# A change to a kernel

A Trainium2 kernel in raw Bass. Each change is traced through the code before it is run; then its result is given, and at the end why.

## The inputs

From the reference program:

~~~python
kernel_name = 'mk_hybrid_d4_jaxref_r8_c36e2b'
~~~

The reference program's inputs, by name, type and shape:

~~~text
L0_attn_a_hidden_states: float32 [2, 1024, 128]
L0_attn_a_Wq: float32 [128, 128]
L0_attn_a_Wk: float32 [128, 128]
L0_attn_a_Wv: float32 [128, 128]
L0_attn_a_Wb: float32 [4, 128]
L0_attn_a_conv_q_w: float32 [128, 4]
L0_attn_a_conv_k_w: float32 [128, 4]
L0_attn_a_conv_v_w: float32 [128, 4]
L0_attn_a_fir_short_filt: float32 [4, 32, 5]
L0_attn_a_fir_long_filt: float32 [4, 32, 64]
L0_attn_a_gate_W1: float32 [128, 144]
L0_attn_a_gate_b1: float32 [128]
L0_attn_a_gate_W2: float32 [4, 128]
L0_attn_a_gate_b2: float32 [4]
L0_attn_a_gate_copy_bias: float32 [4]
L0_attn_a_gate_log_temp: float32 [4]
L0_attn_a_o_norm_w: float32 [32]
L0_attn_a_Wo: float32 [128, 128]
L0_attn_b_W_in: float32 [512, 128]
L0_attn_b_conv_w: float32 [256, 4]
L0_attn_b_conv_b: float32 [256]
L0_attn_b_W_x: float32 [40, 256]
L0_attn_b_W_dt: float32 [256, 8]
L0_attn_b_b_dt: float32 [256]
L0_attn_b_A_log: float32 [256, 16]
L0_attn_b_D: float32 [256]
L0_attn_b_W_out: float32 [128, 256]
L0_ffn_ln_g: float32 [128]
L0_ffn_ln_b: float32 [128]
L0_ffn_abel_w: float32 [128, 128]
L0_ffn_abel_b: float32 [128]
L0_ffn_gate_w_moe: float32 [128, 8]
L0_ffn_gate_b_moe: float32 [8]
L0_ffn_w1: float32 [8, 128, 512]
L0_ffn_b1: float32 [8, 512]
L0_ffn_w2: float32 [8, 512, 128]
L0_ffn_b2: float32 [8, 128]
L0_ffn_gens: float32 [3, 128, 128]
L0_ffn_mix_w: float32 [256, 1]
L0_ffn_mix_b: float32 [1]
L1_attn_a_Wq: float32 [128, 128]
L1_attn_a_Wk: float32 [128, 128]
L1_attn_a_Wv: float32 [128, 128]
L1_attn_a_Wo: float32 [128, 128]
L1_attn_b_w_qk: float32 [128, 128]
L1_attn_b_w_v: float32 [128, 128]
L1_attn_b_w_out: float32 [128, 128]
L1_attn_b_b_out: float32 [128]
L1_attn_b_rotations: float32 [16, 8, 4]
L1_ffn_w1_w: float32 [512, 128]
L1_ffn_w1_s: float32 [512]
L1_ffn_w2_w: float32 [512, 128]
L1_ffn_w2_s: float32 [512]
L1_ffn_h1_w: float32 [512, 512]
L1_ffn_h1_s: float32 [512]
L1_ffn_h2_w: float32 [512, 512]
L1_ffn_h2_s: float32 [512]
L1_ffn_w3_w: float32 [128, 512]
L1_ffn_w3_s: float32 [128]
L2_attn_a_mu0: float32 [128]
L2_attn_a_W_x0: float32 [160, 128]
L2_attn_a_W_x2: float32 [128, 160]
L2_attn_a_x_bias: float32 [5, 128]
L2_attn_a_W_r: float32 [64, 128]
L2_attn_a_W_w1: float32 [64, 128]
L2_attn_a_W_w2: float32 [64, 64]
L2_attn_a_b_w2: float32 [64]
L2_attn_a_W_k: float32 [64, 128]
L2_attn_a_W_v: float32 [128, 128]
L2_attn_a_W_g: float32 [128, 128]
L2_attn_a_bonus: float32 [4, 16]
L2_attn_a_gn_weight: float32 [128]
L2_attn_a_gn_bias: float32 [128]
L2_attn_a_W_o: float32 [128, 128]
L2_attn_b_WQ: float32 [128, 128]
L2_attn_b_WK: float32 [128, 128]
L2_attn_b_WV: float32 [128, 128]
L2_ffn_router_w: float32 [128, 16]
L2_ffn_wg_r: float32 [16, 128, 32]
L2_ffn_wu_r: float32 [16, 128, 32]
L2_ffn_wd_r: float32 [16, 32, 128]
L2_ffn_wg_s: float32 [2, 128, 64]
L2_ffn_wu_s: float32 [2, 128, 64]
L2_ffn_wd_s: float32 [2, 64, 128]
L3_attn_a_queries_weight: float32 [128, 128]
L3_attn_b_Wq: float32 [128, 128]
L3_attn_b_bq: float32 [128]
L3_attn_b_Wk: float32 [128, 128]
L3_attn_b_bk: float32 [128]
L3_attn_b_Wv: float32 [128, 128]
L3_attn_b_bv: float32 [128]
L3_attn_b_Wo: float32 [128, 128]
L3_attn_b_bo: float32 [128]
L3_ffn_Wg: float32 [128, 8]
L3_ffn_W1: float32 [8, 128, 512]
L3_ffn_b1: float32 [8, 512]
L3_ffn_W2: float32 [8, 512, 128]
L3_ffn_b2: float32 [8, 128]
~~~

## The kernel

This version passes the check below. Parts that the changes do not touch are left out, as marked.

~~~python
from contextlib import ExitStack, contextmanager
import numpy as np
import concourse.bass as bass
from concourse import mybir
F32 = mybir.dt.float32
BF16 = mybir.dt.bfloat16
U32 = mybir.dt.uint32
ALU = mybir.AluOpType
ACT = mybir.ActivationFunctionType
AX = mybir.AxisListType
P = 128
D = 128
BATCH = 2
SEQ = 1024
NTOK = BATCH * SEQ
# ... lines 16 to 49 left out
def blk(i, n=BLK):
    return slice(i * n, (i + 1) * n)
# ... lines 52 to 63 left out
    nc, PS = k.nc, k.PS
# ... lines 65 to 68 left out
            def _(pool):
                beside(pool, Link(pool, pool_own))
        @block.tensor
        def _(pe):
            def center(b):
                nc.tensor.matmul(PS[:, b, :], k.center_mat[:, :], src[:, blk(b)], start=True, stop=True).then_inc(centered, 1)
            def variance(b):
                pe.wait_ge(squared, b + 1)
                nc.tensor.matmul(PS[:, 4 + b, :], k.mean_mat[:, :], sq[:, blk(b)], start=True, stop=True).then_inc(var_ready, 1)
            center(0)
            center(1)
            variance(0)
            center(2)
            variance(1)
            center(3)
            variance(2)
            variance(3)
# ... lines 86 to 107 left out
        def _(dve):
            for b in range(NBLK):
                dve.wait_ge(root_done, b + 1)
                nc.vector.tensor_tensor(dst[:, blk(b)], PS[:, b, :], rstd[:, blk(b)], ALU.mult).then_inc(scaled, 1)
def layernorm_twice(k, src, once, twice, gain, shift, beside=None):
    nc, PS = k.nc, k.PS
# ... lines 114 to 118 left out
            def _(pool):
                beside(pool, Link(pool, pool_own))
# ... lines 121 to 204 left out
            def _(pe):
                for t in range(NTILE):
                    mm = nc.tensor.matmul(k.PS[:, 0, t * E:(t + 1) * E], k.XN[:, blk(t, P)], router, start=True, stop=True)
                mm.then_inc(logits_ready, 1)
                pe.wait_ge(oh_done, 1)
                for q in range(kinds):
                    for b in range(NBLK):
                        if q:
                            pe.wait_ge(copied, (q - 1) * NBLK + b + 1)
                        for j in range(BLK // P):
                            mm = nc.tensor.transpose(k.PS[0:E, 1 + b, blk(j, P)], OH[:, q, 4 * b + j, :], k.ident[:, :])
                        mm.then_inc(turned, 1)
            @block.scalar
            def _(act):
                act.wait_ge(shifted, 1)
                if mode == "softmax2":
                    nc.scalar.activation(SC[:, 3, :], SC[:, 0, :], ACT.Sigmoid)
                    nc.scalar.activation(SC[:, 2, :], SC[:, 0, :], ACT.Sigmoid, scale=-1.0).then_inc(exp_done, 1)
                else:
                    nc.scalar.activation(SC[:, 1, :], SC[:, 0, :], ACT.Exp)
                    nc.scalar.activation(EX[:, :, :], EX[:, :, :], ACT.Exp).then_inc(exp_done, 1)
# ... lines 226 to 284 left out
def l3_ffn(k):
    nc, PS, W = k.nc, k.PS, k.W
# ... lines 287 to 289 left out
    with ExitStack() as st:
# ... lines 291 to 328 left out
        with stage(nc, "cleared", "logits_ready", "shifted", "exp_done", "picked", "ranked", "counted", "in_tile", "in_place", "named", "numbered", "found", "placed", "turned", "rows_copied",
# ... lines 330 to 336 left out
            def _(sp):
                for b in range(NBLK):
                    sp.wait_ge(rows_copied, b + 1)
                    sp.dma_start(x_rows[blk(b), :].rearrange("(t p) d -> p t d", p=P), XT[:, TB * b:TB * b + TB, :]).then_inc(rows_stored, 16)
                if fresh:
                    for q in range(2):
                        sp.dma_start(y_rows[blk(q, NTOK), :].rearrange("(t p) d -> p t d", p=P), YG[:, q, :, :]).then_inc(cleared, 16)
                sp.wait_ge(filled, fill_base + 16 * TILES)
                for b in range(NBLK):
                    for q in range(2):
                        sp.dma_start(YG[:, q, TB * b:TB * b + TB, :], y_rows[q * NTOK + b * BLK:q * NTOK + (b + 1) * BLK, :].rearrange("(t p) d -> p t d", p=P)).then_inc(back[b], 16)
            @block.gpsimd
            def _(pool):
# ... lines 350 to 353 left out
                def fill(e):
# ... lines 355 to 537 left out
def expm_product(k):
    nc, PS, g = k.nc, k.PS, k.W["L0_ffn_gens"]
# ... lines 540 to 543 left out
    with ExitStack() as st:
        def sb(n):
            return k.sbuf(st, n, [P, 2, 3, P], F32)
        G2, G4 = sb("ex_g2"), sb("ex_g4")
# ... lines 548 to 589 left out
            def _(act):
                for s in range(2):
                    act.wait_ge(g2_ready, s + 1)
                    nc.scalar.activation(G2[:, s, :, :], triple(s), ACT.Identity).then_inc(g2_copied, 1)
                for s in range(2):
                    act.wait_ge(g4_ready, s + 1)
                    nc.scalar.activation(G4[:, s, :, :], triple(2 + s), ACT.Identity).then_inc(g4_copied, 1)
                for i in range(SQ - 1):
                    act.wait_ge(square_ready, 2 * i + 2)
                    nc.scalar.activation(T[(i + 1) % 2][:, 1, :, :], triple(2 + 2 * i + 1), ACT.Identity).then_inc(square_copied, 1)
# ... lines 600 to 634 left out
def l0_ffn(k):
    nc, PS, W = k.nc, k.PS, k.W
# ... lines 637 to 645 left out
    with ExitStack() as st:
# ... lines 647 to 655 left out
        FIRST, COUNT, FULL = sb("mr_first", [P, E]), sb("mr_count", [P, E]), sb("mr_full", [P, E, NTILE])
# ... lines 657 to 695 left out
        with stage(nc, "logits_ready", "parted", "gated", "picked", "ranked", "counted", "in_tile", "in_place", "named", "numbered", "found", "placed", "stepped", "turned", "rows_copied",
# ... lines 697 to 703 left out
            def _(sp):
                for b in range(NBLK):
                    sp.wait_ge(rows_copied, b + 1)
                    sp.dma_start(x_rows[blk(b), :].rearrange("(t p) d -> p t d", p=P), XT[:, TB * b:TB * b + TB, :]).then_inc(rows_stored, 16)
                sp.wait_ge(filled, fill_base + 16 * TILES)
                for b in range(NBLK):
                    for q in range(2):
                        sp.dma_start(YG[:, q, TB * b:TB * b + TB, :], y_rows[q * NTOK + b * BLK:q * NTOK + (b + 1) * BLK, :].rearrange("(t p) d -> p t d", p=P)).then_inc(back[b], 16)
            @block.gpsimd
            def _(pool):
                def fetch(n):
                    pool.indirect_dma_start(out=XS[:, n, :], out_offset=None, in_=x_rows[:, :], in_offset=bass.IndirectOffsetOnAxis(ap=FROM[:, n:n + 1], axis=0)).then_inc(fetched[n % RINGS], 16)
                def fill(n):
# ... lines 717 to 727 left out
            def _(pe):
# ... lines 729 to 748 left out
                def output(n, step):
# ... lines 750 to 756 left out
                    mm.then_inc(y_ready, 1)
# ... lines 758 to 832 left out
            def _(act):
# ... lines 834 to 848 left out
                for n in range(TILES):
                    step = nc.values_load(STEPS[0:1, 1, n:n + 1], engines=[mybir.EngineType.Activation], min_val=0, max_val=(E - 1) * C, skip_runtime_bounds_check_because=within)
                    if n >= 3:
                        act.wait_ge(y_ready, n - 2)
# ... lines 853 to 868 left out
            def _(dve):
                own = Link(dve, own_d)
                def place(q):
# ... lines 872 to 877 left out
                    nc.vector.tensor_tensor(INTILE[:, q, :, :], NUMBERS[:, :].unsqueeze(1).to_broadcast([P, NTILE, TILES]), TILE[:, q, :].unsqueeze(2).to_broadcast([P, NTILE, TILES]), ALU.is_equal).then_inc(in_tile, 1)
                    own(nc.vector.scalar_tensor_tensor(out=LOW[:, q, :], in0=TILE[:, q, :], scalar=-float(P), in1=SLOT[:, q, :], op0=ALU.mult, op1=ALU.add))
                    for t in range(NTILE):
                        nc.vector.tensor_scalar(INPLACE[:, q, t, :], PLACES[:, :], LOW[:, q, t:t + 1], None, ALU.is_equal).then_inc(in_place, 1)
                        if t == 0:
                            dve.wait_ge(in_tile, q + 1)
                            nc.vector.tensor_tensor(PAYLOAD[:, q, :, 1, :], INTILE[:, q, :, :], NAMES[:, q, :].unsqueeze(2).to_broadcast([P, NTILE, TILES]), ALU.mult).then_inc(numbered, 1)
# ... lines 885 to 894 left out
                for q in range(2):
                    nc.vector.tensor_tensor(OH[:, q, :, :], io, IF[:, q, :].unsqueeze(2).to_broadcast([P, NTILE, E]), ALU.is_equal).then_inc(picked, 1)
# ... lines 897 to 918 left out
                own(nc.vector.tensor_scalar(OVER[:, :], WHOSE[:, :], float(NTOK + P), -float(NTOK), ALU.is_ge, ALU.mult))
# ... lines 920 to 933 left out
                def take(n):
                    step = nc.values_load(STEPS[0:1, 2, n:n + 1], engines=[mybir.EngineType.DVE], min_val=0, max_val=(E - 1) * D, skip_runtime_bounds_check_because=within)
                    dve.wait_ge(y_ready, n + 1)
# ... lines 937 to 985 left out
def l1_ffn(k):
    nc, PS, W = k.nc, k.PS, k.W
    C = 4
    layernorm(k, k.X, k.XN)
    with ExitStack() as st:
# ... lines 991 to 993 left out
        with nc.Fori(0, NTOK - BLK + 1, BLK) as tb:
            with stage(nc, "g_ready", "g_done", "a_done", "h1_ready", "h1_done", "h2_ready", "h2_done", "y_ready", "added") as (block, g_ready, g_done, a_done, h1_ready, h1_done, h2_ready, h2_done, y_ready, added):
                @block.tensor
                def _(pe):
# ... lines 998 to 1015 left out
                    mm.then_inc(y_ready, 1)
                @block.scalar
                def _(act):
                    for c in range(C):
                        act.wait_ge(g_ready, c + 1)
                        nc.scalar.activation(G[:, c, :], PS[:, c, :], ACT.Silu, scale=W["L1_ffn_w1_s"][:, c:c + 1]).then_inc(g_done, 1)
                    for c in range(C):
                        act.wait_ge(h1_ready, c + 1)
                        nc.scalar.activation(HB[:, c, :], PS[:, c, :], ACT.Gelu, scale=W["L1_ffn_h1_s"][:, c:c + 1]).then_inc(h1_done, 1)
                    for c in range(C):
                        act.wait_ge(h2_ready, c + 1)
                        act.wait_ge(a_done, c + 1)
                        nc.scalar.activation(G[:, c, :], PS[:, 4 + c, :], ACT.Gelu, scale=W["L1_ffn_h2_s"][:, c:c + 1]).then_inc(h2_done, 1)
                @block.vector
                def _(dve):
                    for c in range(C):
                        dve.wait_ge(g_done, c + 1)
                        nc.vector.scalar_tensor_tensor(out=HA[:, c, :], in0=PS[:, 4 + c, :], scalar=W["L1_ffn_w2_s"][:, c:c + 1], in1=G[:, c, :], op0=ALU.mult, op1=ALU.mult).then_inc(a_done, 1)
                    dve.wait_ge(y_ready, 1)
                    xb = k.X[:, bass.ds(tb, BLK)]
                    nc.vector.scalar_tensor_tensor(out=xb, in0=PS[:, 0, :], scalar=W["L1_ffn_w3_s"], in1=xb, op0=ALU.mult, op1=ALU.add).then_inc(added, 1)
                    dve.wait_ge(added, 1)
def l2_ffn(k):
    nc, PS, W = k.nc, k.PS, k.W
# ... lines 1040 to 1042 left out
    with ExitStack() as st:
        G = k.sbuf(st, "l2f_G", [P, C + 1, BLK], F32)
        H = k.sbuf(st, "l2f_H", [P, C + 1, BLK], F32)
        with nc.Fori(0, NTOK - BLK + 1, BLK) as tb:
            with stage(nc, "up_ready", "g_done", "h_half", "h_done", "y_ready", "added") as (block, up_ready, g_done, h_half, h_done, y_ready, added):
                @block.tensor
                def _(pe):
# ... lines 1050 to 1064 left out
                    mm.then_inc(y_ready, 1)
                @block.scalar
                def _(act):
                    for c in range(C + 1):
                        act.wait_ge(up_ready, c + 1)
                        nc.scalar.activation(G[:, c, :], PS[:, 3 * (c % 2), :], ACT.Silu).then_inc(g_done, 1)
                @block.vector
                def _(dve):
                    for c in range(C + 1):
                        dve.wait_ge(g_done, c + 1)
                        if c < C:
                            nc.vector.tensor_tensor(G[:, c, :], PS[:, 3 * (c % 2) + 1, :], G[:, c, :], ALU.mult).then_inc(h_half, 1)
                            dve.wait_ge(h_half, c + 1)
                            nc.vector.tensor_tensor(H[:, c, :], PS[:, 3 * (c % 2) + 2, :], G[:, c, :], ALU.mult).then_inc(h_done, 1)
                        else:
                            nc.vector.tensor_tensor(H[:, c, :], PS[:, 3 * (c % 2) + 1, :], G[:, c, :], ALU.mult).then_inc(h_done, 1)
                    dve.wait_ge(y_ready, 1)
                    xb = k.X[:, bass.ds(tb, BLK)]
                    nc.vector.tensor_tensor(xb, PS[:, 6, :], xb, ALU.add).then_inc(added, 1)
                    dve.wait_ge(added, 1)
NEG = -1e30
HG = 4
NT = SEQ // P
def zero_bank(nc, k, bank):
    return nc.tensor.matmul(k.PS[:, bank, :], k.zeros16[:, 0:P], k.zeros16[:, :], start=True, stop=False, skip_group_check=True)
# ... lines 1090 to 1092 left out
def head_attention(k, pre, causal):
    nc, PS, W = k.nc, k.PS, k.W
    HALF = NT // 2
    if causal:
        first = [(i, 0, min(i + 1, HALF) * P) for i in range(NT)] + [(i, BLK, (i + 1) * P) for i in range(HALF, NT)]
        first.sort()
        spans = [(j, j, NT) for j in range(NT)]
    else:
        first = [(i, max(i - 1, 0) * P, min(i + 2, NT) * P) for i in range(NT)]
        spans = [(j, max(j - 1, 0), min(j + 2, NT)) for j in range(NT)]
    second = []
    for h in range(2):
        second += [(h, j, max(lo, HALF * h) * P, min(hi, HALF * h + HALF) * P) for j, lo, hi in spans if lo < HALF * h + HALF and hi > HALF * h]
    G1, G2, NX, UNITS = len(first), len(second), 12, 4 * BATCH
    N1, N2 = HG * G1, HG * G2
# ... lines 1108 to 1113 stand in the diff
    RAW, FULL = (102, 105) if causal else (72, 75)
    with ExitStack() as st:
        def sb(n, shape, dt=F32):
            return k.sbuf(st, n, shape, dt)
        parts = nc.dram_tensor(pre + "parts", (2, 16, 3, 8, NTOK), BF16).ap()
        lows = nc.dram_tensor(pre + "lows", (2, 3, HG, BLK), BF16).ap()
        QX, KX = sb("at_qx", [P, 3, HG, SEQ], BF16), sb("at_kx", [P, 3, HG, SEQ], BF16)
        V1 = sb("at_v", [P, NTILE, 16, 9])
        MP, NM = sb("at_mp", [P, 2, 2, NT, HG]), sb("at_nm", [P, 2, HG, HALF])
        MH, MR = sb("at_mh", [16, 2, 3, P], BF16), sb("at_mr", [16, P])
        RQ = sb("at_rq", [P, 2, HALF, HG])
        ABOVE = sb("at_above", [P, 2, P], BF16)
        if causal:
            SLT = sb("at_slt", [P, 16])
            KROWS = sb("at_krows", [P, SEQ], BF16)
# ... lines 1129 to 1133 left out
        def load(sp, u):
            heads, tokens = slice(HG * (u % 4), HG * (u % 4) + HG), blk(u // 4, SEQ)
            for n in range(3):
                rows = slice(24 * n, 24 * n + 24)
                sp.dma_start(QX[rows, u % 3, :, :], parts[0, heads, :, :, tokens].rearrange("g c d t -> (c d) g t")).then_inc(LOADED[u % 3], 16)
                if causal and n == 0 and u < 3:
                    sp.dma_start(KX[72:96, u, :, :], parts[1, heads, :, :, tokens].rearrange("g c d t -> (c d) g t")).then_inc(LOADED[u], 16)
                for c in range(3):
                    rows = slice(24 * n + 8 * c, 24 * n + 8 * c + 8)
                    sp.dma_start(KX[rows, u % 3, :, :], parts[1, heads, n, :, tokens].rearrange("g d t -> d g t")).then_inc(LOADED[u % 3], 16)
        with ExitStack() as early:
# ... lines 1145 to 1147 left out
            if causal:
# ... lines 1149 to 1151 left out
            def layer_constants(pool, own):
                own(pool.memset(ABOVE[:, :, :], 0.0))
                for n in range(2):
                    sign = 2 * n - 1
                    ins = pool.affine_select(out=ABOVE[:, n, :], in_=ABOVE[:, n, :], compare_op=ALU.is_ge, fill=NEG, base=0, pattern=[[sign, P]], channel_multiplier=-sign)
                own(ins)
                own(pool.memset(V1[:, :, :, 0:1], 1.0))
                if causal:
# ... lines 1160 to 1164 left out
                    own(pool.memset(QX[64:96, :, :, :], 0.0))
                else:
                    own(pool.memset(KX[64:96, :, :, :], 1.0))
            layernorm(k, k.X, k.XN, beside=layer_constants)
            with stage(nc, "proj", "v_proj", "high_done", "rest_done", "mid_done", "low_done", "v_out", "own_d", "rows_known", "rows_started", "rows_made", "slopes_cut", "first_rows") as (
                    block, proj, v_proj, high_done, rest_done, mid_done, low_done, v_out, own_d, rows_known, rows_started, rows_made, slopes_cut, first_rows):
                @block.tensor
                def _(pe):
                    for b in range(NBLK):
                        for side in range(2):
                            m = 2 * b + side
                            if m >= 6:
                                pe.wait_ge(rest_done, m - 5)
                            nc.tensor.matmul(PS[:, m % 6, :], W[pre + ("Wk" if side else "Wq")], k.XN[:, blk(b)], start=True, stop=True).then_inc(proj, 1)
                        if b >= 2:
                            pe.wait_ge(v_out, b - 1)
                        for t in range(HALF):
                            mm = nc.tensor.matmul(PS[:, 6 + b % 2, blk(t, P)], k.XN[:, blk(HALF * b + t, P)], W[pre + "Wv"], start=True, stop=True)
                        mm.then_inc(v_proj, 1)
                @block.scalar
                def _(act):
# ... lines 1186 to 1188 left out
                    for m in range(2 * NBLK):
# ... lines 1190 to 1192 left out
                        nc.scalar.activation(CUT3[:, m % 4, 0, :], PS[:, m % 6, :], ACT.Identity, bias=0.0 if causal else W[pre + ("bk" if m % 2 else "bq")]).then_inc(high_done, 1)
                        if m:
                            mid(m - 1)
                        if causal and m == 2:
# ... lines 1197 to 1200 left out
                def _(dve):
# ... lines 1202 to 1205 left out
                    def rest(m):
# ... lines 1207 to 1209 left out
                        if causal:
# ... lines 1211 to 1213 left out
                    def take_values(b):
# ... lines 1215 to 1217 left out
                        if causal:
                            nc.vector.tensor_copy(out, src).then_inc(v_out, 1)
                        else:
                            bv = W[pre + "bv"].rearrange("p (h d) -> p h d", h=16).unsqueeze(1).to_broadcast([P, HALF, 16, 8])
# ... lines 1222 to 1227 left out
                    def position_rows():
# ... lines 1229 to 1233 left out
                        own(nc.vector.tensor_scalar(SLT[:, :], SH[:, 0, :], RM[:, 3:4], None, ALU.mult))
                        own(nc.vector.scalar_tensor_tensor(out=SLT[:, :], in0=SH[:, 1, :], scalar=RM[:, 4:5], in1=SLT[:, :], op0=ALU.mult, op1=ALU.add))
                        nc.vector.scalar_tensor_tensor(out=SLT[:, :], in0=SH[:, 2, :], scalar=RM[:, 5:6], in1=SLT[:, :], op0=ALU.mult, op1=ALU.add).then_inc(slopes_cut, 1)
                        dve.wait_ge(rows_started, 1)
                        rows = KROWS[96:P, :]
                        nc.vector.scalar_tensor_tensor(out=rows, in0=PLO[96:P, :], scalar=RM[96:P, 1:2], in1=rows, op0=ALU.mult, op1=ALU.add).then_inc(rows_made, 1)
                    for m in range(2 * NBLK):
# ... lines 1241 to 1245 left out
                        if causal and m == 0:
                            row_kinds()
                        if causal and m == 3:
                            position_rows()
                    low(2 * NBLK - 1)
                if causal:
                    @block.gpsimd
                    def _(pool):
                        pool.wait_ge(slopes_cut, 1)
                        pool.wait_ge(rows_made, 1)
                        pool.tensor_copy(QX[96:102, 0, :, :], SLT[96:102, 0:HG].unsqueeze(2).to_broadcast([6, HG, SEQ])).then_inc(first_rows, 1)
                        pool.wait_ge(first_rows, 1)
                @block.sync
                def _(sp):
                    for m in range(2 * NBLK):
# ... lines 1261 to 1265 left out
                            sp.dma_start(parts[m % 2, :, n, :, blk(m // 2)], CUT3[:, m % 4, n, :]).then_inc(STORED[m % 4], 16)
                        if m == 4:
                            for n in range(4):
                                sp.wait_ge(STORED[n], 48)
                            if causal:
                                sp.wait_ge(rows_made, 1)
                                for slot in range(3):
                                    sp.dma_start(KX[96:105, slot, :, :], KROWS[96:105, :].unsqueeze(1).to_broadcast([9, HG, SEQ])).then_inc(PLACED, 16)
                            load(sp, 0)
        def sb(n, shape, dt=F32):
            return k.sbuf(st, n, shape, dt)
# ... lines 1277 to 1285 stand in the diff
                used = {"m": 0, "n": 0, "g": 0, "y": 0}
                def free_misc(kind):
                    if used["m"]:
                        pe.wait_ge(m_split, used["m"])
                    if used["n"]:
                        pe.wait_ge(normed, used["n"])
                    if used["g"]:
                        pe.wait_ge(oc_done, used["g"])
                    if used["y"]:
                        pe.wait_ge(y_added, used["y"])
                    used[kind] += 1
                def score(u, x, g):
                    n = N1 * u + HG * x + g
                    i, c, e = first[x]
                    if x == 0 and g == 0:
                        pe.wait_ge(LOADED[u % 3], 16 * 12 * (u // 3 + 1) + (16 if causal else 0))
                        if causal:
                            pe.wait_ge(PLACED, 48)
                            if u:
                                pe.wait_ge(rows_ready, u)
                    if n >= 3:
                        pe.wait_ge(s_maxed, n - 2)
                    mm = nc.tensor.matmul(PS[:, n % 3, 0:e - c], QX[0:RAW, u % 3, g, blk(i, P)], KX[0:RAW, u % 3, g, c:e], start=True, stop=True)
                    for j in range(c // P, e // P):
                        if j == i if causal else j != i:
                            mm = nc.tensor.matmul(PS[:, n % 3, j * P - c:(j + 1) * P - c], k.identb[:, :], ABOVE[:, 0 if j >= i else 1, :], start=False, stop=True, skip_group_check=True)
                    mm.then_inc(s_ready, 1)
                def score_turned(u, x, g):
                    n = N2 * u + HG * x + g
                    h, j, c, e = second[x]
                    if x == opens[h] and g == 0:
                        pe.wait_ge(LOWERED[h], 16 * (u + 1))
# ... lines 1318 to 1329 stand in the diff
                        zero_bank(nc, k, 6)
                    for g in range(HG):
                        mm = nc.tensor.matmul(PS[32 * g:32 * g + 9, 6, c - BLK * h:e - BLK * h], V1[:, NT * (u // 4) + j, HG * (u % 4) + g, :], PT[:, (G2 * u + x) % SLOTS, g, 0:e - c],
                                              start=False, stop=(x == closes[h]), skip_group_check=True)
                    mm.then_inc(pv_done, 1)
                def turn_maxima(u, h):
                    pe.wait_ge(padded, 2 * u + h + 1)
                    free_misc("m")
                    nc.tensor.transpose(PS[0:16, MISC, 0:P], NM[:, h, :, :].rearrange("p g i -> p (g i)"), k.ident[:, :]).then_inc(m_turned, 1)
                def turn_output(u, h):
                    pe.wait_ge(ot_done, 2 * u + h + 1)
# ... lines 1341 to 1343 left out
                    mm.then_inc(o_turned, 1)
                def gather(b, h):
                    pe.wait_ge(normed, 8 * b + 7 + h)
# ... lines 1347 to 1349 left out
                    mm.then_inc(gathered, 1)
                def project(b, h):
                    free_misc("y")
                    nc.tensor.matmul(PS[:, MISC, :], W[pre + "Wo"], OC[:, h, :], start=True, stop=True).then_inc(y_ready, 1)
                for p in range(UNITS + 2):
                    for x in range(NX):
# ... lines 1356 to 1368 left out
                        for t in range(HG):
                            if p < UNITS and x < G1:
                                score(p, x, t)
                            if 1 <= p <= UNITS and x < G2:
                                score_turned(p - 1, x, t)
                        if 1 <= p <= UNITS and 1 <= x <= G2:
                            values(p - 1, x - 1)
                    if 1 <= p <= UNITS and G2 == NX:
                        values(p - 1, G2 - 1)
            @block.scalar
            def _(act):
                def take_output(u, h):
                    act.wait_ge(pv_done, G2 * u + closes[h] + 1)
                    if u:
                        act.wait_ge(o_turned, 2 * u + h - 1)
                    nc.scalar.activation(OT[:, h, :], PS[:, 6, :], ACT.Identity).then_inc(ot_done, 1)
                def take_gathered(b, h):
                    act.wait_ge(gathered, 2 * b + h + 1)
                    if b:
                        act.wait_ge(y_ready, 2 * b + h - 1)
                    nc.scalar.activation(OC[:, h, :], PS[:, MISC, :], ACT.Identity).then_inc(oc_done, 1)
                for p in range(UNITS + 2):
                    for x in range(NX):
                        if 1 <= p <= UNITS and x < G2:
                            u = p - 1
                            h, j, c, e = second[x]
                            y = G2 * u + x
                            if y >= SLOTS:
                                act.wait_ge(pv_done, y - SLOTS + 1)
                            for t in range(HG):
                                n, g = HG * y + t, t
                                act.wait_ge(st_ready, n + 1)
                                nc.scalar.activation(PT[:, y % SLOTS, g, 0:e - c], PS[:, 3 + n % 3, 0:e - c], ACT.Exp, scale=SCALE).then_inc(exp_done, 1)
                        if 1 <= p <= UNITS and x == closes[0] + 1:
                            take_output(p - 1, 0)
                        if p in (5, 9) and x in (8, 10):
# ... lines 1405 to 1418 stand in the diff
                    sp.wait_ge(m_split, 2 * u + h + 1)
                    sp.dma_start(lows[h].rearrange("c g (i q) -> (g i) c q", q=P), MH[:, h, :, :]).then_inc(LOWS[h], 16)
                    sp.wait_ge(LOWS[h], 16 * (u + 1))
                    sp.dma_start(QX[MROW:MROW + 3, u % 3, :, blk(h)], lows[h]).then_inc(LOWERED[h], 16)
                load(sp, 1)
                for p in range(UNITS + 1):
                    if p:
                        lower(p - 1, 1)
                        if p + 1 < UNITS:
                            if p >= 2:
                                sp.wait_ge(exp_done, N2 * (p - 1))
                            if p == 3:
# ... lines 1431 to 1436 left out
            def _(dve):
                own = Link(dve, own_d)
                def maxima(u, x):
                    i, c, e = first[x]
                    for g in range(HG):
# ... lines 1442 to 1444 left out
                        best = MP[:, u % 2, c // BLK if causal else 0, i, g:g + 1]
                        nc.vector.tensor_reduce(best, sc, AX.X, ALU.max).then_inc(s_maxed, 1)
                def pad(u, h):
# ... lines 1448 to 1450 left out
                    if causal and h:
# ... lines 1452 to 1463 left out
                def normalise(u, h):
                    b, r = u // 4, u % 4
                    dve.wait_ge(o_turned, 2 * u + h + 1)
                    o = PS[:, MISC, :].rearrange("p (t g d) -> p t g d", t=HALF, g=HG)
                    nc.vector.reciprocal(RQ[:, h, :, :], o[:, :, :, 0]).then_inc(rec_done, 1)
                    dve.wait_ge(rec_done, 2 * u + h + 1)
                    out = ON[:, b, HALF * h:HALF * h + HALF, 32 * r:32 * r + 32].rearrange("p t (g d) -> p t g d", g=HG)
                    nc.vector.tensor_tensor(out, o[:, :, :, 1:9], RQ[:, h, :, :].unsqueeze(3).to_broadcast([P, HALF, HG, 8]), ALU.mult).then_inc(normed, 1)
                def add(b, h):
                    dve.wait_ge(y_ready, 2 * b + h + 1)
                    xb = k.X[:, SEQ * b + BLK * h:SEQ * b + BLK * h + BLK]
                    if causal:
                        nc.vector.tensor_tensor(xb, xb, PS[:, MISC, :], ALU.add).then_inc(y_added, 1)
                    else:
                        nc.vector.scalar_tensor_tensor(out=xb, in0=PS[:, MISC, :], scalar=W[pre + "bo"], in1=xb, op0=ALU.add, op1=ALU.add).then_inc(y_added, 1)
# ... lines 1479 to 1498 left out
                dve.wait_ge(y_added, 4)
# ... lines 1500 to 1503 left out
def l2b(k):
    nc, PS, W = k.nc, k.PS, k.W
    with ExitStack() as st:
# ... lines 1507 to 1513 left out
        PT = sb("l2b_pt", [P, NT, P])
        small = sb("l2b_s", [P, 2, 4])
        O, = sb("l2b_o", [P, P]),
        def layer_constants(pool, own):
            own(pool.memset(CM[:, :], 0.0))
            own(pool.affine_select(out=CM[:, :], in_=CM[:, :], compare_op=ALU.is_ge, fill=NEG, base=SEQ - P, pattern=[[-1, SEQ]], channel_multiplier=1))
            own(pool.memset(BIG[:, :], NEG))
        layernorm(k, k.X, k.XN, beside=layer_constants)
        with nc.Fori(0, NTOK - SEQ + 1, SEQ) as tok:
            with stage(nc, "x_copied", "proj", "own_d", "own_a") as (block, x_copied, proj, own_d, own_a):
                @block.scalar
                def _(act):
                    nc.scalar.activation(XB[:, :], k.XN[:, bass.ds(tok, SEQ)], ACT.Identity).then_inc(x_copied, 1)
                    for n in range(2):
                        act.wait_ge(proj, 3 + n)
                        nc.scalar.activation(V[:, blk(n, 4), :], PS[:, 4 + n, :].rearrange("p (a b) -> p a b", b=P), ACT.Identity).then_inc(own_a, 1)
                @block.tensor
                def _(pe):
                    pe.wait_ge(x_copied, 1)
                    for n, w in enumerate(("L2_attn_b_WQ", "L2_attn_b_WK")):
                        for h in range(2):
                            mm = nc.tensor.matmul(PS[:, 2 * n + h, :], W[w], XB[:, blk(h)], start=True, stop=True)
                        mm.then_inc(proj, 1)
                    for n in range(2):
                        for t in range(4):
                            mm = nc.tensor.matmul(PS[:, 4 + n, blk(t, P)], XB[:, blk(4 * n + t, P)], W["L2_attn_b_WV"], start=True, stop=True)
                        mm.then_inc(proj, 1)
                @block.vector
                def _(dve):
                    own = Link(dve, own_d)
                    dve.wait_ge(proj, 1)
                    for h in range(2):
                        own(nc.vector.tensor_scalar(QT[:, blk(h)], PS[:, h, :], 128.0 ** -0.5, None, ALU.mult))
                    dve.wait_ge(proj, 2)
                    for h in range(2):
                        own(nc.vector.tensor_copy(KT[:, blk(h)], PS[:, 2 + h, :]))
            with stage(nc, "scores", "masked", "exp_done", "turned", "pt_done", "o_ready", "o_done", "o_turned", "added", "own_d") as (block, scores, masked, exp_done, turned, pt_done, o_ready, o_done, o_turned, added, own_d):
                score_bank = lambda i: 6 if i % 2 else 0
                @block.tensor
                def _(pe):
# ... lines 1554 to 1560 left out
                    def turn_output(i):
# ... lines 1562 to 1564 left out
                        nc.tensor.transpose(PS[:, 5, 0:P], O[:, :], k.ident[:, :]).then_inc(o_turned, 1)
                    score(0)
                    for i in range(NT):
                        if i + 1 < NT:
                            score(i + 1)
                        pe.wait_ge(exp_done, i + 1)
# ... lines 1571 to 1578 left out
                        for j in range(i + 1):
                            mm = nc.tensor.matmul(PS[:, 4, 0:P], PT[:, j, :], V[:, j, :], start=(j == 0), stop=(j == i))
# ... lines 1581 to 1583 left out
                def _(act):
                    for i in range(NT):
                        w = (i + 1) * P
                        act.wait_ge(masked, i + 1)
                        if i >= 2:
                            act.wait_ge(turned, i - 1)
                            act.wait_ge(o_done, i - 1)
                        nc.scalar.activation(E[:, i % 2, 0:w], Z[:, i % 2, 0:w], ACT.Exp, bias=small[:, i % 2, 1:2], accum_out=small[:, i % 2, 2:3]).then_inc(exp_done, 1)
                @block.vector
                def _(dve):
                    own = Link(dve, own_d)
                    def mask(i):
# ... lines 1596 to 1599 left out
                        if i >= 2:
                            dve.wait_ge(exp_done, i - 1)
# ... lines 1602 to 1609 left out
                    def add(i):
                        dve.wait_ge(o_turned, i + 1)
# ... lines 1612 to 1632 left out
def l3a(k):
    nc, PS, W = k.nc, k.PS, k.W
    with ExitStack() as st:
# ... lines 1636 to 1639 left out
        PT = sb("l3a_pt", [P, 2, 4, 4, P])
# ... lines 1641 to 1657 left out
        with stage(nc, "km_done", "proj", "q_done", "xm_done", "scored", "masked", "summed", "s_done", "out_ready", "added") as (block, km_done, proj, q_done, xm_done, scored, masked, summed, s_done, out_ready, added):
            @block.tensor
            def _(pe):
# ... lines 1661 to 1665 left out
                def scores(c):
# ... lines 1667 to 1670 left out
                    for s in range(4):
                        for g in range(4):
                            rows = slice(32 * g, 32 * g + 32)
# ... lines 1674 to 1680 left out
                def outer(c):
                    nc.tensor.matmul(PS[:, 6, 0:P], XT[:, c % 4, :], XT[:, c % 4, :], start=(c % NT == 0), stop=True, skip_group_check=True).then_inc(summed, 1)
                def values(c):
                    pe.wait_ge(masked, 2 * c + 2)
                    pe.wait_ge(xm_done, c + 1)
                    for s in range(4):
                        for g in range(4):
                            rows = slice(32 * g, 32 * g + 32)
# ... lines 1689 to 1720 left out
            def _(pool):
                for c in range(NTILE):
                    pool.wait_ge(q_done, c + 1)
                    if c >= 4:
                        pool.wait_ge(out_ready, c - 3)
                    pool.tensor_tensor(XM[:, c % 4, :, :], XT[:, c % 4, :].unsqueeze(1).to_broadcast([P, 4, P]), CMASK[:, :, :], ALU.mult).then_inc(xm_done, 1)
            @block.vector
            def _(dve):
                def mask(c):
# ... lines 1730 to 1732 left out
                    for g in (0, 2):
                        sc = PS[:, g:g + 2, :].rearrange("p g (s q) -> p g s q", q=P)
                        nc.vector.tensor_tensor(PT[:, c % 2, g:g + 2, :, :], sc, TRI[:, :].unsqueeze(1).unsqueeze(1).to_broadcast([P, 2, 4, P]), ALU.mult).then_inc(masked, 1)
# ... lines 1736 to 1757 left out
def l0b(k):
    nc, PS, W = k.nc, k.PS, k.W
    NS, R = 16, 8
    ROWS, UNITS = R + 2 * NS, BATCH * NS
    pre = "L0_attn_b_"
    with ExitStack() as st:
# ... lines 1764 to 1786 left out
        with stage(nc, "u_ready", "z_ready", "u_kept", "tapped", "z_done", "conv_done", "uc_done", "x_ready", "x_kept", "dt_ready", "abs_done", "exp_done", "ln_done", "rect_done", "dt_done", "b_stored", "own_a", "own_d") as (
# ... lines 1788 to 1790 left out
            def _(sp):
                for b in range(NBLK):
                    sp.wait_ge(x_kept, b + 1)
                    sp.dma_start(b_rows[:, blk(b)], XD[R:R + NS, blk(b)]).then_inc(b_stored, 16)
                sp.wait_ge(b_stored, 16 * NBLK)
# ... lines 1796 to 1829 left out
            def _(act):
# ... lines 1831 to 1847 left out
                def soften(b):
                    for h in range(2):
                        act.wait_ge(dt_ready, 2 * b + h + 1)
                        if b >= 2:
                            act.wait_ge(exp_done, 2 * (b - 2) + h + 1)
                        nc.scalar.activation(E1[:, b % 2, h, :], PS[:, 4 * (b % 2) + 2 + h, :], ACT.Abs, bias=W[pre + "b_dt"][:, h:h + 1]).then_inc(abs_done, 1)
                    for h in range(2):
# ... lines 1855 to 1857 left out
                        nc.scalar.activation(E2[:, b % 2, h, :], E1[:, b % 2, h, :], ACT.Exp, scale=-1.0).then_inc(exp_done, 1)
                    for h in range(2):
                        act.wait_ge(exp_done, 2 * b + h + 1)
# ... lines 1861 to 1916 left out
            def _(sp):
                for u in range(UNITS):
                    s, n = u // NS, u % NS
                    if u >= 4:
                        sp.wait_ge(bu_done, 2 * (u - 3))
                    sp.dma_start(BS[u % 4], b_rows[n:n + 1, s * SEQ:(s + 1) * SEQ].to_broadcast([P, SEQ])).then_inc(spread[u % 4], 16)
            @block.gpsimd
            def _(pool):
                for u in range(UNITS):
                    pool.wait_ge(spread[u % 4], 16 * (u // 4 + 1))
                    for h in range(2):
                        m = 2 * u + h
                        if m >= 3:
                            pool.wait_ge(scanned, m - 2)
                        pool.tensor_tensor(BU[:, m % 3, :], DU[:, u // NS, h, :], BS[u % 4], ALU.mult).then_inc(bu_done, 1)
# ... lines 1932 to 1963 left out
            def _(act):
                for u in range(UNITS):
                    s, n = u // NS, u % NS
                    for h in range(2):
                        m = 2 * u + h
                        if m:
                            act.wait_ge(scanned, m)
                        nc.scalar.activation(wide(6), DT[:, s, h, :], ACT.Exp, scale=A[:, h, n:n + 1]).then_inc(a_done, 1)
                        if m == 2 * NS:
                            for g in range(2):
                                act.wait_ge(y_added, 2 * NS - 1 + g)
                                nc.scalar.activation(YS[:, g, :], wide(2 * g), ACT.Identity).then_inc(y_kept, 1)
# ... lines 1976 to 2005 left out
    own(pool.affine_select(out=v, in_=v, compare_op=ALU.is_ge, fill=0.0, base=0, pattern=[[-size, P // size], [0, size]], channel_multiplier=1))
    own(pool.affine_select(out=v, in_=v, compare_op=ALU.is_ge, fill=0.0, base=size - 1, pattern=[[size, P // size], [0, size]], channel_multiplier=-1))
def l2a(k):
    nc, PS, W = k.nc, k.PS, k.W
    DK, HEADS, VG = 16, 4, 8
    GROUPS = P // VG
    UNITS, SPREADS = BATCH * GROUPS, BATCH * HEADS
# ... lines 2013 to 2015 left out
    with ExitStack() as st:
# ... lines 2017 to 2023 left out
        def rows(at, n):
            return arena[:, at * BLK:(at + n) * BLK]
# ... lines 2026 to 2057 left out
            def _(sp):
                for b in range(NBLK):
                    sp.wait_ge(p_kept, KINDS * b + V_KEPT)
                    sp.dma_start(v_rows[:, blk(b)], V[:, blk(b)]).then_inc(stored, 16)
                sp.wait_ge(stored, 16 * NBLK)
# ... lines 2063 to 2135 left out
            def _(pool):
                for b in range(NBLK):
                    for i in range(KINDS):
                        pool.wait_ge(mixed, KINDS * b + i + 1)
                        pool.tensor_tensor(XX[:, b % 2, i, :], XX[:, b % 2, i, :], k.XN[:, blk(b)], ALU.add).then_inc(xx_done, 1)
# ... lines 2141 to 2185 left out
            def _(sp):
                for u in range(UNITS):
                    s, j = u // GROUPS, u % GROUPS
                    if u >= 4:
                        sp.wait_ge(kv_done, u - 3)
                    sp.dma_start(VS[u % 4], v_rows[VG * j:VG * j + VG, s * SEQ:(s + 1) * SEQ].unsqueeze(0).to_broadcast([DK, VG, SEQ])).then_inc(spread[u % 4], 16)
            @block.gpsimd
            def _(pool):
                for u in range(UNITS):
                    g = u // PER_HEAD
                    pool.wait_ge(spread[u % 4], 16 * (u // 4 + 1))
                    pool.wait_ge(k_kept, g + 1)
                    if u >= 3:
                        pool.wait_ge(scanned, u - 2)
                    pool.tensor_tensor(KV[u % 3], VS[u % 4], KS[g % 2], ALU.mult).then_inc(kv_done, 1)
# ... lines 2201 to 2341 left out
def l0a(k):
    nc, PS, W = k.nc, k.PS, k.W
# ... lines 2344 to 2347 left out
    PIECE, SLOTS = 4, 4
# ... lines 2349 to 2351 left out
    with ExitStack() as st:
# ... lines 2353 to 2360 left out
        ARENA = sb("dl_arena", [P, 27264])
# ... lines 2362 to 2391 left out
        PT = ARENA[:, 20608:20608 + 4096].rearrange("p (a b c d) -> p a b c d", a=2, b=2, c=2)
# ... lines 2393 to 2578 left out
        def upto(table, u, s):
            pair, second = order(u) // 2, order(u) % 2
            return pair * 2 * sum(table) + 2 * sum(table[:s]) + second * table[s] + table[s]
        with stage(nc, "made", "fixed", "copied", "turned", "window_done", "slot0_in", "slot1_in", "slot2_in", "slot3_in", "ks_ready", "s_done", "o_taken", "fir_ready", "fir_done", "stored0", "stored1", "back_in") as (block, made, fixed, copied, turned, window_done, slot0_in, slot1_in, slot2_in, slot3_in, ks_ready, s_done, o_taken, fir_ready, fir_done, stored0, stored1, back_in):
# ... lines 2583 to 2585 left out
            rows = [slice(32 * h, 32 * h + 32) for h in range(4)]
# ... lines 2587 to 3016 left out
def l1b(k):
    nc, PS, W = k.nc, k.PS, k.W
# ... lines 3019 to 3021 left out
    UNITS, ITEMS, OWN_SLOTS = 2 * BATCH, HG * NT, 4
    MROW = 96
    with ExitStack() as st:
# ... lines 3025 to 3029 left out
        QX, KX = sb("ls_qx", [P, 2, HG, SEQ], BF16), sb("ls_kx", [P, 2, HG, SEQ], BF16)
# ... lines 3031 to 3038 left out
        RQ, base = sb("ls_rq", [P, 2, HALF, HG]), sb("ls_base", [P, 2])
# ... lines 3040 to 3045 left out
        def load(sp, u):
            b, r, s = u // 2, u % 2, u % 2
            tokens = blk(b, SEQ)
            for p, (qp, kp) in enumerate(PAIRS[16]):
                rows = slice(16 * p, 16 * p + 16)
# ... lines 3051 to 3299 left out
        PT = [own_slots[:, n, :] for n in range(OWN_SLOTS)] + [k.XN[:, 0:SEQ], k.XN[:, SEQ:NTOK], k.lnA[:, 0:SEQ], k.lnA[:, SEQ:NTOK]]
        SLOTS = len(PT)
# ... lines 3302 to 3716 left out
    return sum(columns(shape) for shape in group.values())
# ... lines 3718 to 3733 left out
        def _(sp):
            for c in range(LOAD_PARTS):
                part = slice(c * n // LOAD_PARTS, (c + 1) * n // LOAD_PARTS)
                sp.dma_start(k.ffn_place[:, part], k.ins["ffn_" + layer][:, part]).then_inc(k.ffn_loaded, 16)
# ... lines 3738 to 3742 left out
        def _(sp):
            sp.wait_ge(sem, count)
def constants(k, st):
# ... lines 3746 to 3764 left out
        own(pool.affine_select(out=k.identb[:, :], in_=k.identb[:, :], compare_op=ALU.not_equal, fill=1.0, base=0, pattern=[[-1, P]], channel_multiplier=1))
        own(pool.memset(k.head_row[:, :], 0.0))
        own(pool.affine_select(out=k.head_row[:, :], in_=k.head_row[:, :], compare_op=ALU.not_equal, fill=1.0, base=0, pattern=[[-32, 4]], channel_multiplier=1))
    k.more.append(attention_constants)
    k.identb = sb("identb", [P, P], BF16)
    with stage(nc, "own_p") as (block, own_p):
        @block.gpsimd
        def _(pool):
# ... lines 3773 to 3782 left out
            own(pool.affine_select(out=k.sel16[:, :, :].rearrange("e c (q r) -> e c q r", r=32), in_=k.sel16[:, :, :].rearrange("e c (q r) -> e c q r", r=32),
                                   compare_op=ALU.not_equal, fill=1.0, base=0, pattern=[[-4, 4], [-1, 4], [0, 32]], channel_multiplier=1))
# ... lines 3785 to 3799 left out
        k.PS = st.enter_context(nc.psum_tensor("PS", [P, 8, BLK], F32))
# ... lines 3801 to 3810 left out
            def _(sp):
                sp.dma_start(places["L0"][:, :], ins["small_L0"]).then_inc(gens_loaded, 16)
                for b in range(NBLK):
                    sp.dma_start(k.X[:, blk(b)], ins["x"][:, blk(b)]).then_inc(small_loaded, 16)
                for g in SMALL_W:
                    if g != "L0":
                        sp.dma_start(places[g][:, :], ins["small_" + g]).then_inc(small_loaded, 16)
# ... lines 3818 to 3837 left out
            def _(sp):
                for b in range(NBLK):
                    sp.dma_start(out[:, blk(b)], k.X[:, blk(b)]).then_inc(stored, 16)
                sp.wait_ge(stored, 16 * NBLK)
# ... lines 3842 to 3945 left out
~~~

## The check

Each version is built for the chip and then run in the instruction-level simulator with its race detector on. The run must end, and the outputs must be finite and agree with the reference within bounds. A version can fail by a data race, a semaphore race, a deadlock, NaN or inf, wrong values, a read of memory that it has not written, or a refusal by the build. The simulator fills memory that was never written with NaN and refuses most reads of bytes that still belong to an earlier tile.

## Change 1, to the kernel above

~~~diff
--- before.py
+++ after.py
@@ -1108,6 +1108,7 @@
     opens = [min(y for y in range(G2) if second[y][0] == h) for h in range(2)]
     closes = [max(y for y in range(G2) if second[y][0] == h) for h in range(2)]
     cuts = [[i for i in range(NT) if (i == j if causal else abs(i - j) == 1) and c <= i * P < e] for h, j, c, e in second]
+    cut_count = lambda u, x: u * sum(len(c) for c in cuts) + sum(len(c) for c in cuts[:x])
     SLOTS = 3
     SCALE = 8.0 ** -0.5
     MROW = 102 if causal else 72
@@ -1277,9 +1278,9 @@
         PT = sb("at_pt", [P, SLOTS, HG, BLK])
         OT, ON, OC = sb("at_ot", [P, 2, BLK]), sb("at_on", [P, BATCH, NT, P]), sb("at_oc", [P, 2, BLK])
         with stage(nc, "rows_ready", "s_ready", "s_maxed", "padded", "m_turned", "own_d", "m_split", "st_ready", "exp_done", "pv_done",
-                   "ot_done", "o_turned", "rec_done", "normed", "gathered", "oc_done", "y_ready", "y_added") as (
+                   "ot_done", "o_turned", "rec_done", "normed", "gathered", "oc_done", "y_ready", "y_added", "cut_done") as (
                 block, rows_ready, s_ready, s_maxed, padded, m_turned, own_d, m_split, st_ready, exp_done, pv_done,
-                ot_done, o_turned, rec_done, normed, gathered, oc_done, y_ready, y_added):
+                ot_done, o_turned, rec_done, normed, gathered, oc_done, y_ready, y_added, cut_done):
             MISC = 7
             @block.tensor
             def _(pe):
@@ -1318,12 +1319,15 @@
                     if n >= 3:
                         pe.wait_ge(exp_done, n - 2)
                     mm = nc.tensor.matmul(PS[:, 3 + n % 3, 0:e - c], KX[0:FULL, u % 3, g, blk(j, P)], QX[0:FULL, u % 3, g, c:e], start=True, stop=True)
-                    for i in cuts[x]:
-                        mm = nc.tensor.matmul(PS[:, 3 + n % 3, i * P - c:(i + 1) * P - c], k.identb[:, :], ABOVE[:, 1 if i <= j else 0, :], start=False, stop=True, skip_group_check=True)
+                    if causal:
+                        for i in cuts[x]:
+                            mm = nc.tensor.matmul(PS[:, 3 + n % 3, i * P - c:(i + 1) * P - c], k.identb[:, :], ABOVE[:, 1, :], start=False, stop=True, skip_group_check=True)
                     mm.then_inc(st_ready, 1)
                 def values(u, x):
                     h, j, c, e = second[x]
                     pe.wait_ge(exp_done, N2 * u + HG * x + HG)
+                    if cuts[x] and not causal:
+                        pe.wait_ge(cut_done, cut_count(u, x + 1))
                     if x == opens[h]:
                         if u or h:
                             pe.wait_ge(ot_done, 2 * u + h)
@@ -1405,14 +1409,27 @@
                             take_gathered(p // 9, x // 10)
                     if 1 <= p <= UNITS:
                         take_output(p - 1, 1)
-            if causal:
-                @block.gpsimd
-                def _(pool):
-                    for u in range(1, UNITS):
-                        r = u % 4
-                        if u >= 3:
-                            pool.wait_ge(exp_done, N2 * (u - 2))
-                        pool.tensor_copy(QX[96:102, u % 3, :, :], SLT[96:102, HG * r:HG * r + HG].unsqueeze(2).to_broadcast([6, HG, SEQ])).then_inc(rows_ready, 1)
+            @block.gpsimd
+            def _(pool):
+                def rows(u):
+                    r = u % 4
+                    if u >= 3:
+                        pool.wait_ge(exp_done, N2 * (u - 2))
+                    pool.tensor_copy(QX[96:102, u % 3, :, :], SLT[96:102, HG * r:HG * r + HG].unsqueeze(2).to_broadcast([6, HG, SEQ])).then_inc(rows_ready, 1)
+                def cut(u, x):
+                    h, j, c, e = second[x]
+                    pool.wait_ge(exp_done, N2 * u + HG * x + HG)
+                    for i in cuts[x]:
+                        sign = 1 if i <= j else -1
+                        v = PT[:, (G2 * u + x) % SLOTS, :, i * P - c:(i + 1) * P - c]
+                        pool.affine_select(out=v, in_=v, compare_op=ALU.is_ge, fill=0.0, base=0, pattern=[[0, HG], [sign, P]], channel_multiplier=-sign).then_inc(cut_done, 1)
+                for p in range(UNITS + 1):
+                    if causal and p + 1 < UNITS:
+                        rows(p + 1)
+                    if p and not causal:
+                        for x in range(G2):
+                            if cuts[x]:
+                                cut(p - 1, x)
             @block.sync
             def _(sp):
                 def lower(u, h):
~~~

### Trace

1. The hunks in order.
- `cut_count` is added: it converts (u, x) into a running total of the entries of `cuts`.
- The stage gains one semaphore, `cut_done`, at the end of both the name list and the tuple.
- In `score_turned`, the `identb` × `ABOVE` matmuls into banks 3 to 5 now run only when `causal`, with index 1.
- `values` gains a `cut_done` wait when `cuts[x] and not causal`.
- The gpsimd block becomes unconditional. `rows(u)` holds the old copy into `QX[96:102]`, and `cut(u, x)` does an in-place `affine_select` on `PT`.

2. Names. `cut_count` reads only `cuts`, defined on the line above it. Its inner variable `c` belongs to the generator expressions, so nothing outside is overwritten. The stage has 20 names on both sides, with `cut_done` last in each.

3. Causal path on the PE. In causal mode `cuts` keeps only `i == j`. The old index `1 if i <= j else 0` is then always 1, so the literal 1 is the same matmul. `values` adds no wait, because of `not causal`.

4. Causal path on gpsimd. The old loop ran u = 1 to UNITS-1. With UNITS = 8, the new loop has p = 0 to 8 and calls `rows(p + 1)` while `p + 1 < 8`, hence u = 1 to 7. Is any wait lost? The `if u >= 3` wait on `N2 * (u - 2)` is copied whole, and `rows_ready` still rises once per u. `SLT` exists only when causal, and `rows` is called only when causal. The causal half is unchanged in effect.

5. Non-causal geometry. NT = 8, HALF = 4, P = 128. `second` for h = 0 takes j = 0 to 4, and for h = 1 takes j = 3 to 7, so G2 = 10. Entries of `cuts` per x:
- h = 0: j=0 gives i=1; j=1 gives 0,2; j=2 gives 1,3; j=3 gives 2 (i range 2..3); j=4 has c=384, e=512 and gives 3.
- h = 1: j=3 gives 4; j=4 gives 5; j=5 gives 4,6; j=6 gives 5,7; j=7 gives 6.
The counts are 1,2,2,1,1,1,1,2,2,1, total 14 per unit. No x is empty.

6. Is the mask orientation the same? The old addend put `ABOVE[:, n, :]` through an identity, so partition p is the key within block j and column q is the query within block i. `ABOVE` keeps `sign*q - sign*p >= 0` with `sign = 2 * n - 1`, and n was 1 for i <= j. The new call has `sign = 1 if i <= j else -1`, `pattern=[[0, HG], [sign, P]]` and `channel_multiplier=-sign`: the same expression, repeated over the four heads. For i = j-1 it keeps q >= p, a key distance of 128 + p - q <= 128; for i = j+1 it keeps p >= q, the mirror. The band agrees.

7. Slice and operand. `PT` is `[P, SLOTS, HG, BLK]` in F32. `v` is `[128, 4, 128]`, matching a pattern of counts 4 and 128. For x = 4: i=3, c=384, columns 0:128, width 128. For x = 1: i=2, c=0, columns 256:384 of a 384-wide area. ACT wrote columns `0:e - c`, so every byte read has been written. The operand is SBUF, so the gpsimd ban on PSUM is not touched. In-place `affine_select` with a zero step appears in `sel16`, which the kernel also builds on gpsimd.

8. Could the unmasked exponent go bad? The maxima come from `score`, whose `ABOVE` matmul for `j != i` remains, so the max is over the band only. An out-of-band score may exceed it, making exp greater than 1. Overflow needs SCALE × difference near 88, a raw score gap of about 250 with SCALE 0.354, on projections of layer-normed tokens with 8 dimensions per head. Weights are not visible, but that size is improbable. Such entries are replaced by 0.0 through a select rather than a multiply, so a large finite value does not leak. In-band values are as before, and the old masked value was exp of about -3.5e29, zero as well.

9. Write to cut to read, first trips. u=0, x=0: ACT's four activations raise `exp_done` to 4; pool waits `N2*0 + 4*0 + 4` = 4, then one select makes `cut_done` 1. PE `values(0,0)` waits `exp_done` 4 and `cut_count(0,1)` = 1. x=1: pool waits 8, two selects to 3; PE waits 3. Middle: u=3, x=4 gives 42 + 7 = 49. Last: u=7, x=9 gives 98 + 14 = 112, and the loop p = 1 to 8 makes 8 × 14 = 112 increments. The thresholds meet.

10. Can a later select supply an earlier count? The Trainium skill calls gpsimd's queue strict FIFO, yet warns that one Q7 core may start the next instruction before others finish. It says an instruction completes when all eight cores are done; each core takes selects in order, so the all-core completion of select n+1 cannot precede that of select n. The two selects of one x touch disjoint columns (x=1: 0:128 and 256:384), and per-partition work stays within a core.

11. Slot reuse with SLOTS = 3. For y = 3 ACT overwrites slot 0 after `pv_done` 1, which `values(0,0)` raises after its `cut_done` wait. So the select on slot 0, the PE read and ACT's rewrite form one chain. At y = 10 (u=1, x=0), slot 1 was last y = 7, ordered by `pv_done` 8. The pool's next access to that slot waits for the new `exp_done`.

12. Deadlock? PE issues `score_turned(p-1, x)` before `values(p-1, x-1)`. The select for x-1 needs only `exp_done` through x-1, whose scores PE issued one trip earlier, and ACT for that y needs `values` of y-3, already issued. The final `values(u, 9)` falls at x = 10 < NX = 12. ACT's `take_output` needs `pv_done` for values behind it. Pool waits on nothing from the PE directly, and what it needs through ACT comes from PE work already issued, so no cycle is created.

13. Removed PE matmuls. The first matmul has `start=True, stop=True`, and `mm` still exists for `then_inc(st_ready, 1)`. Banks 3 to 5 are still guarded by `exp_done, n - 2`. `zero_bank` in `values` is untouched.

14. Weighing: no fault was found. The riskiest new access is the in-place rewrite of `PT` between ACT and PE, closed by `pe.wait_ge(cut_done, cut_count(u, x + 1))` and ACT's `pv_done` wait. The residual risk is an unseen score magnitude overflowing before the select. The expected result is a pass.

Verdict before the run: it passes the check (chance of passing: 90 in 100).

### Result

The version passed the check.

## Why change 1 passed

A near version produced NaN or inf:

~~~text
NonfiniteError: dt.float32@PS_set+1536:[[4096, 128], [1, 512]]_acted has 4 nonfinite elements, 0.006103515625%
~~~

From that version to this one:

~~~diff
--- before.py
+++ after.py
@@ -1319,9 +1319,13 @@
                     if n >= 3:
                         pe.wait_ge(exp_done, n - 2)
-                    nc.tensor.matmul(PS[:, 3 + n % 3, 0:e - c], KX[0:FULL, u % 3, g, blk(j, P)], QX[0:FULL, u % 3, g, c:e], start=True, stop=True).then_inc(st_ready, 1)
+                    mm = nc.tensor.matmul(PS[:, 3 + n % 3, 0:e - c], KX[0:FULL, u % 3, g, blk(j, P)], QX[0:FULL, u % 3, g, c:e], start=True, stop=True)
+                    if causal:
+                        for i in cuts[x]:
+                            mm = nc.tensor.matmul(PS[:, 3 + n % 3, i * P - c:(i + 1) * P - c], k.identb[:, :], ABOVE[:, 1, :], start=False, stop=True, skip_group_check=True)
+                    mm.then_inc(st_ready, 1)
                 def values(u, x):
                     h, j, c, e = second[x]
                     pe.wait_ge(exp_done, N2 * u + HG * x + HG)
-                    if cuts[x]:
+                    if cuts[x] and not causal:
                         pe.wait_ge(cut_done, cut_count(u, x + 1))
                     if x == opens[h]:
@@ -1423,5 +1427,5 @@
                     if causal and p + 1 < UNITS:
                         rows(p + 1)
-                    if p:
+                    if p and not causal:
                         for x in range(G2):
                             if cuts[x]:
~~~

The easiest place to break is the exponent: the non-causal `cut` masks after `ACT.Exp`, so the exponent now sees scores that were masked before. The row maximum still comes from `score`, which adds `ABOVE`, so a removed entry may exceed it.

For causal layers the change keeps the addend ahead of the exponent with `if causal:` and `for i in cuts[x]:`, and runs `cut` only under `if p and not causal:`. The near version had neither that addend in `score_turned` nor the `not causal` condition on `cut`, so causal diagonal blocks were exponentiated with future keys unmasked.

The message fits. `PS_set+1536` is bank 3, a `score_turned` bank, and 4 of 128 × 512 elements is 0.0061%. Width 512 points to causal, because non-causal pieces are at most 384 wide. Causal pieces 512 wide that hold a diagonal block are j=0 in half 0 and j=4 in half 1. Likely the position rows (`SLT`, `KROWS`) raise future keys far above the maximum; their values are not printed. A later select to 0.0 does not help, since the simulator flagged the activation result itself.

The deciding rule, from code and message: mask before `Exp`, or otherwise keep its input from overflowing, where a removed score may far exceed the maximum. Non-causal layers have no such position rows, and the run shows that they stay finite.

The trace in hindsight. The decisive steps are 8, which names the overflow, and 3, which shows that causal masking still precedes `Exp`; step 3 treats it as unchanged code and does not see that it is what keeps the result finite. Step 2 is false: "The stage has 20 names on both sides"; the stage is given 19 names (10, then 9 ending in `cut_done`), and the tuple holds the same 19 after `block`. Other numbers recount correctly: 14 cuts per unit, 49, 112, and a raw gap of about 249 for overflow. Step 8 rested on a guess ("that size is improbable") with unprinted weights; the pass settles it for these non-causal inputs only. The pass also bears out the ordering in steps 9 to 12 in the simulator; on a chip, not run.

To carry over. When a mask moves from before an exponent to after it, check for each kind of layer whether removed scores can far exceed a maximum taken over kept ones, especially where position terms are added.
